# A change to a kernel

A Trainium2 kernel in raw Bass. Each change is traced through the code before it is run; then its result is given, and at the end why.

## The inputs

From the reference program:

~~~python
kernel_name = 'mk_cond_resid_d1_seqx_r4_586c96'
~~~

The reference program's inputs, by name, type and shape:

~~~text
x: float32 [128, 64, 1024]
cond_512: float32 [128, 128]
L0_cond_weights: float32 [4, 64, 64, 3]
L0_cond_biases: float32 [4, 64]
L0_cond_mod_w: float32 [4, 64, 128]
L0_cond_mod_b: float32 [4, 64]
~~~

## The kernel

This version passes the check below. Parts that the changes do not touch are left out, as marked.

~~~python
from contextlib import ExitStack
import concourse.bass as bass
from concourse import mybir
ALU = mybir.AluOpType
ACT = mybir.ActivationFunctionType
F32 = mybir.dt.float32
F32R = mybir.dt.float32r
B = 128
C = 64
NG = 4
NGR = B // NG
NC = NG * C
# ... lines 13 to 27 stand in the diff
ORDER = PROLOGUE + [x for b in range(B) for x in units_of(b)]
PLACE = {x: n for n, x in enumerate(ORDER)}
def build(nc, xin, xe, cw, a2, b1, q3, ed, wt, mwt, bb, st, eye, out):
    with ExitStack() as ctx:
        def sb(name, shape, dt=F32):
            return ctx.enter_context(nc.sbuf_tensor(name, shape, dt))
        def sem(name):
            return ctx.enter_context(nc.semaphore(name))
# ... lines 36 to 45 stand in the diff
        Q2f = sb("Q2f", [128, 3, NC])
        Q2h = sb("Q2h", [128, 3, NC], F32R)
        Q2l = sb("Q2l", [128, 2, NC], F32R)
        Q3f = sb("Q3f", [128, 2, NC])
        Q3h = sb("Q3h", [128, 2, NC], F32R)
        Q3l = sb("Q3l", [128, NC], F32R)
        ID = sb("ID", [128, NC])
        A2h = sb("A2h", [128, 512], F32R)
        A2l = sb("A2l", [128, 512], F32R)
        B1h = sb("B1h", [128, 6, 2, C], F32R)
        B1l = sb("B1l", [128, 6, 2, C], F32R)
        B1dh = sb("B1dh", [128, 3, 2, C], F32R)
        B1dl = sb("B1dl", [128, 3, 2, C], F32R)
        Ch = sb("Ch", [128, 4, 128], F32R)
# ... lines 60 to 67 stand in the diff
        AA = sb("AA", [128, 4, B])
        DD = sb("DD", [128, 4, B])
        RR = sb("RR", [128, 4, B])
        tmp = sb("tmp", [128, 4, B])
        kt = sb("kt", [128, B])
        D10 = sb("D10", [128, B])
        D10c = sb("D10c", [128, B])
        D21 = sb("D21", [128, B])
        D32 = sb("D32", [128, B])
        inv3 = sb("inv3", [128, B])
        b0z = sb("b0z", [128, B])
        cv = sb("cv", [128, B])
# ... lines 80 to 131 stand in the diff
            return eng.matmul(o, wl_, rh, start=False, stop=last)
        def lone_mm(eng, o, wh_, wl_, r, first, last):
            eng.matmul(o, wh_, r, start=first, stop=False)
            return eng.matmul(o, wl_, r, start=False, stop=last)
# ... lines 136 to 147 stand in the diff
            edge_at[(0, k)] = (0, k)
        for c in range(1, B // EC):
            for k in range(4):
                edge_at[(EC // NG * c - 5 + k, 3)] = (c, k)
        lo, hi = slice(0, 64), slice(64, 128)
# ... lines 153 to 202 stand in the diff
                sp.wait_ge(s_st[i], 16 * len(range(i, NQ, TR)))
        @block.tensor
        def _(pe):
            def conv(b):
# ... lines 207 to 225 stand in the diff
                if n >= NP:
                    pe.wait_ge(s_ce, n - NP + 1)
                def a_(o, p, d, first, last):
                    w = [t[:, 256 * p + 128 * d:256 * p + 128 * d + 128] for t in (A2h, A2l)]
                    if p == 0:
# ... lines 231 to 243 left out
                if u == 0:
                    pe.wait_ge(s_q3h, g + 1)
                    pe.wait_ge(s_q3l, 2 * g + 2)
# ... lines 247 to 250 left out
                    m = a_(o[0], 1, 1, True, True)
                elif u == 2:
                    pe.wait_ge(s_q2h, 2 * g + 2)
                    pe.wait_ge(s_q2l, 2 * g + 2)
                    b_(o[0], 0, 0, True, False)
# ... lines 256 to 261 stand in the diff
                    b_(o[0], 2, 1, False, False)
                    b_(o[0], 2, 2, False, True)
                    m = b_(o[1], 3, 2, True, True)
                elif u == 4:
                    pe.wait_ge(s_gh, 2 * g + 1)
                    pe.wait_ge(s_gl, 3 * g + 1)
# ... lines 268 to 270 left out
                elif u == 5:
                    pe.wait_ge(s_gh, 2 * g + 2)
                    pe.wait_ge(s_gl, 3 * g + 3)
# ... lines 274 to 280 left out
            def edge(c, k):
                pe.wait_ge(s_ed, 5 * c + k + 1)
# ... lines 283 to 289 left out
                elif k == 2:
                    for t in range(3):
                        m = pe.matmul(pe_[:, 0:10 * EC], E[:, 2, t, :], U[:, :, t:t + 10], start=t == 0, stop=t == 2)
                else:
                    for t in range(3):
                        m = pe.matmul(pe_[:, 0:4 * EC], E[:, 3, t, :], XB[:, :, t:t + 7:2], start=t == 0, stop=t == 2)
                m.then_inc(s_e, 1)
# ... lines 297 to 303 stand in the diff
            pe.wait_ge(s_sc, SC_SQ)
            for l in (0, 1, 3):
                m = pe.matmul(ps[:, l * 128:l * 128 + 128], WSQ[:, l, :], tmp[0:64, l, :], start=True, stop=True)
            m.then_inc(s_pp, 1)
# ... lines 308 to 317 stand in the diff
            pe.matmul(pe_[:, 0:128], WSM1[:].rearrange("p r i -> p (r i)"), tmp[0:64, 0, :], start=True, stop=True
                      ).then_inc(s_pp, 1)
            for x in PROLOGUE[9:]:
                unit(*x)
            pe.wait_ge(s_sc, SC_K2)
            pe.matmul(pe_[:, 0:128], WSM[:, 0, :], tmp[0:64, 1, :], start=True, stop=True).then_inc(s_pp, 1)
            pe.wait_ge(s_sc, SC_K3)
            pe.matmul(pe_[:, 0:128], WSM[:, 1, :], tmp[0:64, 3, :], start=True, stop=True).then_inc(s_pp, 1)
            for b in range(B):
                for x in units_of(b):
                    unit(*x)
                conv(b)
                if divmod(b, NG) in edge_at:
# ... lines 331 to 353 stand in the diff
                    act.wait_ge(s_c, cnt(g - 1, 1))
                act.copy(Q3h[:], Q3f[:]).then_inc(s_q3h, 1)
            def high(g, u):
                act.wait_ge(s_ce, cnt(g, u))
                if u < 2:
                    v = slice(0, 2) if u == 0 else slice(2, 3)
                    if g:
                        act.wait_ge(s_c, cnt(g - 1, 3))
                    act.copy(Q2h[:, v], Q2f[:, v]).then_inc(s_q2h, 1)
                elif u < 4:
                    v = slice(0, 2) if u == 2 else slice(2, 4)
                    if g:
                        act.wait_ge(s_c, cnt(g - 1, 6))
                    act.copy(Gh[:, v], Gf[:, v]).then_inc(s_gh, 1)
                else:
# ... lines 369 to 460 stand in the diff
                    pool.wait_ge(s_q2h, 2 * g + 1)
                    pool.tensor_tensor(Q2l[:], Q2f[:, 0:2], r32(Q2h[:, 0:2]), ALU.subtract).then_inc(s_q2l, 1)
# ... lines 463 to 469 stand in the diff
                    pool.tensor_tensor(Gl[:, 0:2], Gf[:, 0:2], r32(Gh[:, 0:2]), ALU.subtract).then_inc(s_gl, 1)
                elif u == 3:
# ... lines 472 to 513 stand in the diff
                    q3_low(g + 3)
                if b % Q == 1 and b > Q:
                    finish(b // Q - 1)
            finish(NQ - 1)
        @block.vector
        def _(dve):
            chain = [0]
            def link(ins):
                chain[0] += 1
                ins.then_inc(s_ch, 1)
                dve.wait_ge(s_ch, chain[0])
            def reached(ins):
                ins.then_inc(s_sc, 1)
            tt = dve.tensor_tensor
            bias = lambda l: BB[:, 0, l:l + 1]
# ... lines 529 to 534 stand in the diff
                src = pg[n % NP]
                two, lone = v3(src[:, :], 2), v3(src[:, 0:NC], 1)
                if u < 2:
                    if g:
                        dve.wait_ge(s_q2h, 2 * g - 1 + u)
                        dve.wait_ge(s_q2l, 2 * g - 1 + u)
                    if u == 0:
                        m = tt(v4(Q2f[:, 0:2]), two, bc2(gs(D21, g), 2, C), ALU.mult)
                    else:
                        m = tt(v4(Q2f[:, 2:3]), lone, bc2(gs(D21, g), 1, C), ALU.mult)
                elif u < 4:
                    if g:
                        dve.wait_ge(s_gh, 2 * g - 3 + u)
                        dve.wait_ge(s_gl, 3 * g - 2 if u == 2 else 3 * g)
# ... lines 549 to 570 stand in the diff
                if k == 0:
                    v = Y1[:, :, 0:7]
                    link(tt(v, pe_[:, 0:7 * EC].rearrange("p (b n) -> p b n", n=7), bc(b0z[:, cs], 7), ALU.add))
                    tt(ZE[lo, :, 1:8], v[lo], bc(D10[lo, cs], 7), ALU.mult)
                    tt(ZE[hi, :, 0:7], v[hi], bc(D10[hi, cs], 7), ALU.mult).then_inc(s_ed, 1)
                elif k == 1:
# ... lines 577 to 591 left out
                    m.then_inc(s_ed, 1)
                elif k == 2:
                    v = Y1[:, :, 0:10]
                    link(tt(v, pe_[:, 0:10 * EC].rearrange("p (b n) -> p b n", n=10), bc(DD[:, 2, cs], 10), ALU.mult))
                    for h, o in ((lo, 2), (hi, 0)):
                        m = dve.tensor_scalar(HH[h, :, o:o + 10], v[h], BB[h, 0, 2:3], None, ALU.add)
                    link(m)
# ... lines 599 to 605 stand in the diff
                    link(tt(v, pe_[:, 0:4 * EC].rearrange("p (b n) -> p b n", n=4), bc(DD[:, 3, cs], 4), ALU.mult))
                    for h, n, x in ((lo, 0, 1), (hi, 2, 4)):
                        for r, d in ((0, lo), (1, hi)):
                            m = dve.scalar_tensor_tensor(
                                out=EP[d, cs, n:n + 2], in0=v[h, :, r:r + 3:2], scalar=BB[h, 0, 3:4],
                                in1=XE[h, cs, x + r:x + r + 3:2], op0=ALU.add, op1=ALU.add)
                    m.then_inc(s_ed, 1)
            def newton(l):
                link(tt(tmp[:, l], RR[:, l], RR[:, l], ALU.mult))
                link(tt(tmp[:, l], tmp[:, l], AA[:, l], ALU.mult))
# ... lines 616 to 623 stand in the diff
            dve.wait_ge(s_pp, 1)
            link(tt(S[:], psv, bc(BB[:, 1, :], B), ALU.add))
            reached(tt(tmp[:, 2], S[:, 2], S[:, 2], ALU.mult))
            tt(tmp[:, 0:2], S[:, 0:2], S[:, 0:2], ALU.mult)
# ... lines 628 to 678 stand in the diff
            tt(WSM1[:], WSM1[:], w1(2), ALU.add)
            link(tt(WSM, WT[:, 2:4, 0], WT[:, 2:4, 1], ALU.add))
            tt(WSM, WSM, WT[:, 2:4, 2], ALU.add)
            reached(dve.tensor_scalar(tmp[:, 0], DD[:, 1], bias(0), None, ALU.mult))
# ... lines 683 to 685 left out
            dve.wait_ge(s_pp, 4)
# ... lines 687 to 692 left out
            dve.wait_ge(s_pp, 5)
            link(tt(kt[:], pe_[:, 0:128], DD[:, 2, :], ALU.mult))
            link(dve.tensor_scalar(kt[:], kt[:], bias(2), None, ALU.add))
            reached(tt(tmp[:, 3], kt[:], S[:, 3, :], ALU.mult))
            dve.wait_ge(s_pp, 6)
# ... lines 698 to 726 stand in the diff
        for r in range(2):
            for h in range(2):
                t = 2 * d + h - r
                if 0 <= t < 3: cw[r, :, d, h, :] = w[0, :, :, t]
                if 2 * d + h < 3: cw[r, :, 2 + d, h, :] = w[0, :, :, 2 * d + h]
    a2 = np.zeros((2, C, 8, C), f)
    for s in range(4):
        a2[:, :, 4 + s, :] = w[2, :, :, min(s, 2)]
# ... lines 735 to 744 stand in the diff
            q3[r, :, p, :] = w[3, :, :, min(2 * p + r, 2)].T
    ed = np.zeros((2, C, 4, 3, 2, C), f)
    for s in range(2):
        ed[s, :, :, :, s, :] = w.transpose(2, 0, 3, 1)
        ed[s, :, 1, :, s, :] = w[1].transpose(0, 2, 1)
    wt = w.transpose(2, 0, 3, 1)
    wt = np.stack([wt, wt], axis=3)
# ... lines 752 to 758 stand in the diff
_ORDER = ["xin", "xe", "cw", "a2", "b1", "q3", "ed", "wt", "mwt", "bb", "st", "eye"]
def kernel(x, cond_512, L0_cond_weights, L0_cond_biases, L0_cond_mod_w, L0_cond_mod_b):
    import numpy as np
    import concourse.bacc as bacc
    from concourse.bass_utils import run_bass_kernel_spmd
    d = layouts(*(np.asarray(a) for a in (x, cond_512, L0_cond_weights, L0_cond_biases, L0_cond_mod_w,
                                          L0_cond_mod_b)))
    nc = bacc.Bacc("TRN2", target_bir_lowering=False, num_devices=1)
    arrays = {f"in_{n}": d[n] for n in _ORDER}
    args = [nc.dram_tensor(f"in_{n}", d[n].shape, F32, kind="ExternalInput").ap() for n in _ORDER]
# ... lines 769 to 773 stand in the diff
~~~

## The check

Each version is built for the chip and then run in the instruction-level simulator with its race detector on. The run must end, and the outputs must be finite and agree with the reference within bounds. A version can fail by a data race, a semaphore race, a deadlock, NaN or inf, wrong values, a read of memory that it has not written, or a refusal by the build. The simulator fills memory that was never written with NaN and refuses most reads of bytes that still belong to an earlier tile. The race detector takes semaphore waits and drains, with what follows from them, as order. Queue order serves between TensorE's matmuls and transposes, except in the row-tile case below; on another engine it does not order a compute instruction's write after an earlier compute instruction's read, whatever the distance. It also counts as data races, when nothing orders them, two engines on one PSUM bank and 32-partition quadrant, reads included; two matmuls from different row tiles of one tiling mode into one bank and quadrant; and two Pool instructions in which different Q7 cores both read or both write the same 16 partitions, the cores being counted from each operand's start partition. A wait on an engine's compute instruction covers its earlier compute instructions. Most reads of SBUF or PSUM bytes last written under another tensor's name are refused, padding included.

## Change 1, to the kernel above

~~~diff
--- before.py
+++ after.py
@@ -13,15 +13,17 @@
 Q = 2
 NQ = B // Q
 L2 = 512
-XW = L2 + 4
+HW = L2 // 2 + 2
+XW = 3 * HW
 EC = 32
-XR = 4
-XH = 3
+XR = 3
+XH = 2
 TR = 3
-NP = 3
+NP = 4
+ND = 5
 EPS = 1e-8 * (C * 9)
 PROLOGUE = [(0, 0), (0, 1), (0, 2), (0, 3), (1, 0), (1, 1), (0, 4), (0, 5), (0, 6), (1, 2), (1, 3)]
-SLOTS = [[(1, 4), (2, 0), (2, 1)], [(1, 5), (1, 6)], [(2, 2)], [(2, 3)]]
+SLOTS = [[(1, 4), (1, 5), (1, 6)], [(2, 0), (2, 1)], [(2, 2)], [(2, 3)]]
 def units_of(b):
     g, i = divmod(b, NG)
     return [(g + d, u) for d, u in SLOTS[i] if g + d < NGR]
@@ -36,10 +38,11 @@
         X = sb("X", [128, XR, Q, XW])
         xh = sb("xh", [128, XH, Q, XW], F32R)
         xl = sb("xl", [128, XH, Q, XW], F32R)
+        M = sb("M", [128, 2, 256])
         T = sb("T", [128, TR, Q, L2])
-        Wf = sb("Wf", [128, 5, NC])
-        Wh = sb("Wh", [128, 2, 5 * NG, 2, C], F32R)
-        Wl = sb("Wl", [128, 2, 5 * NG, 2, C], F32R)
+        Wf = sb("Wf", [128, 8, NC])
+        W = sb("W", [128, 2, 7, 2, 2, NC], F32R)
+        Wx = sb("Wx", [128, 2, NC], F32R)
         Gf = sb("Gf", [128, 4, NC])
         Gh = sb("Gh", [128, 4, NC], F32R)
         Gl = sb("Gl", [128, 3, NC], F32R)
@@ -60,8 +63,6 @@
         Cl = sb("Cl", [128, 4, 128], F32R)
         q3s = sb("q3s", [128, 2, C])
         E = sb("E", [128, 4, 3, 128])
-        MW = sb("MW", [128, 4, 128])
-        ST = sb("ST", [128, B])
         BB = sb("BB", [128, 2, 4])
         EYE = sb("EYE", [128, C])
         S = sb("S", [128, 4, B])
@@ -80,52 +81,57 @@
         one = sb("one", [128, 1])
         XE = sb("XE", [128, B, 9])
         EP = sb("EP", [128, B, 4])
-        XS = sb("XS", [128, EC, 9])
         ZE = sb("ZE", [128, EC, 8])
         Y = sb("Y", [128, EC, 14])
         U = sb("U", [128, EC, 12])
         HH = sb("HH", [128, EC, 12])
-        XB = sb("XB", [128, EC, 9])
-        Y1 = sb("Y1", [128, EC, 13])
-        Y2 = sb("Y2", [128, EC, 12]); PAD = sb("PAD", [128, 4900])
         WSM1 = sb("WSM1", [64, 2, C])
+        WS = sb("WS", [64, 768])
         b1s = sb("b1s", [128, 14, C])
-        A2f = sb("A2f", [128, 512])
-        Cf = sb("Cf", [128, 4, 128])
         Tw = T[0:64].rearrange("p s q k -> p (s q k)")
         WT = Tw[:, 0:1536].rearrange("p (l t m) -> p l t m", l=4, t=3)
         SQ = Tw[:, 1536:3072].rearrange("p (l t m) -> p l t m", l=4, t=3)
-        WSQ = X[0:64, XR - 1, 0, 0:512].rearrange("p (l m) -> p l m", l=4)
-        WSM = X[0:64, XR - 1, 1, 0:256].rearrange("p (l m) -> p l m", l=2)
-        b1p = Wf[:].rearrange("p v n -> p (v n)")
-        b1w = b1s[:].rearrange("p s i -> p (s i)")
+        WSQ = WS[:, 0:512].rearrange("p (l m) -> p l m", l=4)
+        WSM = WS[:, 512:768].rearrange("p (l m) -> p l m", l=2)
+        flat = lambda t, a, e: t[:].rearrange("p a b -> p (a b)")[:, a:e]
+        MW = flat(Gf, 0, 512).rearrange("p (l m) -> p l m", l=4)
+        ST = flat(Gf, 512, 512 + B)
+        b1p = flat(Wf, 0, 14 * C)
+        A2f = flat(Wf, 1024, 1536)
+        Cf = flat(Wf, 1536, 2048).rearrange("p (d m) -> p d m", d=4)
+        b1w = flat(b1s, 0, 14 * C)
+        XS = flat(b1s, 0, 9 * EC).rearrange("p (b n) -> p b n", n=9)
+        XB = flat(b1s, 9 * EC, 18 * EC).rearrange("p (b n) -> p b n", n=9)
+        Y1 = flat(AA, 0, 13 * EC).rearrange("p (b n) -> p b n", n=13)
+        Y2 = flat(RR, 0, 12 * EC).rearrange("p (b n) -> p b n", n=12)
         def psum(name):
             return ctx.enter_context(nc.psum_tensor(name, [128, 512], F32))
         po = [psum("po0"), psum("po1")]
         pg = [psum(f"pg{i}") for i in range(NP)]
         pe_ = psum("pe")
         ps = psum("ps")
+        pm = [ps[:, 0:256], ps[:, 256:512]]
         s_in = {n: sem("i_" + n) for n in ("mwt", "st", "bb", "wt", "q3", "a2", "cw", "b1", "ed", "xe", "eye")}
         s_x = [sem(f"x{i}") for i in range(XR)]
         s_st = [sem(f"st{i}") for i in range(TR)]
         s_w = [sem("w0"), sem("w1")]
-        s_xh, s_xl = sem("xh"), sem("xl")
+        s_ab, s_xh, s_xl, s_mm, s_m, s_ws = sem("ab"), sem("xh"), sem("xl"), sem("mm"), sem("m"), sem("ws")
         s_o, s_t, s_fin = sem("o"), sem("t"), sem("fin")
         s_c, s_ce = sem("c"), sem("ce")
         s_q3f, s_q3h, s_q3l = sem("q3f"), sem("q3h"), sem("q3l")
         s_q2h, s_q2l, s_gh, s_gl, s_wh, s_wl = (sem(n) for n in ("q2h", "q2l", "gh", "gl", "wh", "wl"))
         s_id = sem("id")
         s_e, s_ed = sem("e"), sem("ed")
-        s_a2 = sem("a2l")
-        s_pp, s_ch, s_one, s_ms, s_sq, s_sc, s_k0, s_b1 = (
-            sem(n) for n in ("pp", "ch", "one", "ms", "sq", "sc", "k0", "b1"))
-        SC_SQ2, SC_A2, SC_SQ, SC_A, SC_D, SC_K1, SC_K2, SC_K3, SC_CV = range(1, 10)
-        K_A2, K_C, K_B1, K_B1D = 1, 2, 4, 8
+        s_a2, s_cl = sem("a2l"), sem("cl")
+        s_pp, s_ch, s_one, s_ms, s_sq, s_sc, s_k0, s_b1, s_bs = (
+            sem(n) for n in ("pp", "ch", "one", "ms", "sq", "sc", "k0", "b1", "bs"))
+        SC_SQ2, SC_A2, SC_SQ, SC_D32, SC_A, SC_D, SC_K1, SC_K2, SC_K3, SC_CV = range(1, 11)
+        K_A2, K_C, K_B1, K_B1D = 1, 2, 3, 4
         r32 = lambda ap: ap.bitcast(F32)
         def bc(ap, n):
             return ap.unsqueeze(2).to_broadcast([ap.shape[0], ap.shape[1], n])
         def bc2(ap, v, n):
-            return ap.unsqueeze(1).unsqueeze(3).to_broadcast([ap.shape[0], v, ap.shape[1], n])
+            return ap.unsqueeze(1).unsqueeze(2).to_broadcast([ap.shape[0], v, n, ap.shape[1]])
         def split_mm(eng, o, wh_, wl_, rh, rl, first, last):
             eng.matmul(o, wh_, rh, start=first, stop=False)
             eng.matmul(o, wh_, rl, start=False, stop=False)
@@ -136,12 +142,9 @@
         def lone_low(eng, h, f):
             return eng.tensor_tensor(h, f, r32(h), ALU.subtract)
         gs = lambda ap, g: ap[:, g * NG:(g + 1) * NG]
-        v3 = lambda ap, v: ap.rearrange("p (v b o) -> p v b o", v=v, b=NG)
-        v4 = lambda ap: ap.rearrange("p v (b o) -> p v b o", b=NG)
-        def wv(t, g, v):
-            if t is Wf:
-                return t[:, v].rearrange("p v (b o) -> p (v b) o", b=NG)
-            return t[:, g % 2, v.start * NG:v.stop * NG, 0, :]
+        v3 = lambda ap, v: ap.rearrange("p (v o b) -> p v o b", v=v, b=NG)
+        v4 = lambda ap: ap.rearrange("p v (o b) -> p v o b", b=NG)
+        q3b = lambda: q3s[:].unsqueeze(3).to_broadcast([128, 2, C, NG])
         cnt = lambda g, u: PLACE[g, u] + 1
         edge_at = {}
         for k in range(4):
@@ -153,50 +156,50 @@
         block = ctx.enter_context(nc.Block())
         @block.sync
         def _(sp):
-            for n, dst, src in (("mwt", MW[:], mwt.rearrange("p (l m) -> p l m", l=4)),
+            for n, dst, src in (("mwt", MW, mwt.rearrange("p (l m) -> p l m", l=4)),
+                                ("b1", b1w[:, 2 * C:6 * C], b1),
                                 ("bb", BB[:], bb.rearrange("p (k l) -> p k l", k=2)),
-                                ("b1", b1w, b1),
                                 ("q3", q3s[:], q3.rearrange("p (k o) -> p k o", k=2)),
                                 ("eye", EYE[:], eye)):
                 sp.dma_start(dst, src).then_inc(s_in[n], 16)
             def load(n):
                 if n >= XR:
                     sp.wait_ge(s_xl, n - XR + 1)
-                sp.dma_start(X[:, n % XR], xin[n * Q:(n + 1) * Q].rearrange("b p k -> p b k")
+                sp.dma_start(X[:, n % XR, :, 0:2 * HW], xin[n * Q:(n + 1) * Q].rearrange("b p k -> p b k")
                              ).then_inc(s_x[n % XR], 16)
             def store(n):
                 sp.wait_ge(s_fin, n + 1)
                 sp.dma_start(out[n * Q:(n + 1) * Q].rearrange("b p k -> p b k"), T[:, n % TR]
                              ).then_inc(s_st[n % TR], 16)
             def cross(g, part):
-                sp.wait_ge(s_wh, 2 * g + part + 1)
-                sp.wait_ge(s_wl, 2 * g + part + 1)
-                a, e = (0, 2) if part == 0 else (2, 5)
-                f = min(e, 4)
-                for t in (Wh, Wl):
-                    w = r32(t[:, g % 2])
-                    sp.dma_start(w[hi, a * NG:e * NG, 1, :], w[lo, a * NG:e * NG, 0, :]).then_inc(s_w[g % 2], 16)
-                    sp.dma_start(w[lo, (a + 1) * NG:(f + 1) * NG, 1, :], w[hi, a * NG:f * NG, 0, :]
-                                 ).then_inc(s_w[g % 2], 16)
-            for n in range(XR - 1):
+                w = r32(W[:, g % 2])
+                if part == 0:
+                    sp.wait_ge(s_wh, 4 * g + 2)
+                    sp.wait_ge(s_wl, 4 * g + 2)
+                    sp.dma_start(w[hi, 0:5, :, 1], w[lo, 0:5, :, 0]).then_inc(s_w[g % 2], 16)
+                    sp.dma_start(w[lo, 1:5, :, 1], w[hi, 0:4, :, 0]).then_inc(s_w[g % 2], 16)
+                    sp.dma_start(w[lo, 5, :, 1], w[hi, 0, :, 0]).then_inc(s_w[g % 2], 16)
+                else:
+                    sp.wait_ge(s_wh, 4 * g + 4)
+                    sp.wait_ge(s_wl, 4 * g + 4)
+                    sp.dma_start(w[hi, 5:7, :, 1], w[lo, 5:7, :, 0]).then_inc(s_w[g % 2], 16)
+                    sp.dma_start(w[lo, 6, :, 1], r32(Wx[hi])).then_inc(s_w[g % 2], 16)
+            for n in range(XR):
                 load(n)
             sp.dma_start(XE[:], xe).then_inc(s_in["xe"], 16)
             cross(0, 0)
             cross(0, 1)
-            sp.wait_ge(s_sc, SC_CV)
-            load(XR - 1)
             for g in range(NGR):
                 n = NG // Q * g
                 if n + XR < NQ:
                     load(n + XR)
+                if n:
+                    store(n - 1)
                 if g + 1 < NGR:
                     cross(g + 1, 0)
-                if n:
-                    store(n - 1)
+                    cross(g + 1, 1)
                 if n + 1 + XR < NQ:
                     load(n + 1 + XR)
-                if g + 1 < NGR:
-                    cross(g + 1, 1)
                 store(n)
             store(NQ - 1)
             for i in range(TR):
@@ -207,19 +210,25 @@
                 g, i = divmod(b, NG)
                 n, q = divmod(b, Q)
                 if i == 0:
-                    pe.wait_ge(s_wh, 2 * g + 2)
-                    pe.wait_ge(s_wl, 2 * g + 2)
-                    pe.wait_ge(s_w[g % 2], 8 * 16 * (g // 2 + 1))
+                    pe.wait_ge(s_wh, 4 * g + 4)
+                    pe.wait_ge(s_wl, 4 * g + 4)
+                    pe.wait_ge(s_w[g % 2], 16 * ND * (g // 2 + 1))
                 if q == 0:
                     pe.wait_ge(s_xh, n + 1)
                     pe.wait_ge(s_xl, n + 1)
+                def part(o, blocks, x):
+                    for j, v in enumerate(blocks):
+                        w = [W[:, g % 2, v, t].rearrange("p r (o b) -> p (r o) b", b=NG)[:, :, i] for t in range(2)]
+                        m = split_mm(pe, o, w[0], w[1], *[t[:, n % XH, q, x + j:x + j + 256] for t in (xh, xl)],
+                                     j == 0, j == len(blocks) - 1)
+                    return m
+                if b >= 2:
+                    pe.wait_ge(s_m, b - 1)
+                part(pm[b % 2], (5, 6, 4), HW).then_inc(s_mm, 1)
                 if b >= 2:
                     pe.wait_ge(s_t, b - 1)
-                for j in range(5):
-                    w = [t[:, g % 2, j * NG + i].rearrange("p r o -> p (r o)") for t in (Wh, Wl)]
-                    m = split_mm(pe, po[b % 2][:, :], w[0], w[1], xh[:, n % XH, q, j:j + L2], xl[:, n % XH, q, j:j + L2],
-                                 j == 0, j == 4)
-                m.then_inc(s_o, 1)
+                part(po[b % 2][:, 0:256], (0, 2, 4), 0)
+                part(po[b % 2][:, 256:512], (1, 3), 2 * HW).then_inc(s_o, 1)
             def unit(g, u):
                 n = PLACE[g, u]
                 o = [pg[n % NP][:, 0:NC], pg[n % NP][:, NC:2 * NC]]
@@ -256,6 +265,8 @@
                     b_(o[0], 0, 1, False, True)
                     b_(o[1], 1, 0, True, False)
                     b_(o[1], 1, 1, False, False)
+                    if g == 0:
+                        pe.wait_ge(s_b1, 2)
                     m = b_(o[1], 1, 2, False, True)
                 elif u == 3:
                     b_(o[0], 2, 0, True, False)
@@ -297,7 +308,7 @@
             for n in ("mwt", "st"):
                 pe.wait_ge(s_in[n], 16)
             for l in range(4):
-                m = pe.matmul(ps[:, l * 128:l * 128 + 128], MW[:, l, :], ST[:, :], start=True, stop=True)
+                m = pe.matmul(ps[:, l * 128:l * 128 + 128], MW[:, l, :], ST, start=True, stop=True)
             m.then_inc(s_pp, 1)
             pe.wait_ge(s_sc, SC_SQ2)
             pe.matmul(ps[:, 256:384], WSQ[:, 2, :], tmp[0:64, 2, :], start=True, stop=True).then_inc(s_pp, 1)
@@ -308,10 +319,10 @@
             pe.wait_ge(s_a2, 1)
             for x in PROLOGUE[:2]:
                 unit(*x)
-            pe.wait_ge(s_b1, 8)
+            pe.wait_ge(s_b1, 1)
             for x in PROLOGUE[2:6]:
                 unit(*x)
-            pe.wait_ge(s_sc, SC_D)
+            pe.wait_ge(s_cl, 1)
             for x in PROLOGUE[6:9]:
                 unit(*x)
             pe.wait_ge(s_sc, SC_K1)
@@ -331,23 +342,21 @@
                     edge(*edge_at[divmod(b, NG)])
         @block.scalar
         def _(act):
-            for n, dst, src in (("st", ST[:], st),
-                                ("wt", WT, wt.rearrange("p (l t m) -> p l t m", l=4, t=3)),
-                                ("a2", A2f[:], a2), ("cw", Cf[:], cw.rearrange("p (d m) -> p d m", d=4)),
+            for n, dst, src in (("st", ST, st), ("wt", WT, wt.rearrange("p (l t m) -> p l t m", l=4, t=3)),
+                                ("a2", A2f, a2), ("cw", Cf, cw.rearrange("p (d m) -> p d m", d=4)),
                                 ("ed", E[:], ed.rearrange("p (l t m) -> p l t m", l=4, t=3))):
                 act.dma_start(dst, src).then_inc(s_in[n], 16)
             def x_high(n):
-                act.wait_ge(s_x[n % XR], 16 * (n // XR + 1))
+                act.wait_ge(s_ab, 2 * n + 2)
                 if n >= XH:
                     act.wait_ge(s_o, Q * (n - XH + 1))
                 act.copy(xh[:, n % XH], X[:, n % XR]).then_inc(s_xh, 1)
-            def t_out(b):
-                n = b // Q
-                act.wait_ge(s_o, b + 1)
-                if b % Q == 0 and n >= TR:
-                    act.wait_ge(s_st[n % TR], 16 * (n // TR))
-                act.activation(T[:, n % TR, b % Q], po[b % 2][:, :], ACT.Identity,
-                               bias=cv[:, b:b + 1], scale=DD[:, 3, b:b + 1]).then_inc(s_t, 1)
+            def m_out(b):
+                act.wait_ge(s_mm, b + 1)
+                if b >= 2:
+                    act.wait_ge(s_t, b - 1)
+                act.activation(M[:, b % 2, :], pm[b % 2], ACT.Identity,
+                               bias=cv[:, b:b + 1], scale=DD[:, 3, b:b + 1]).then_inc(s_m, 1)
             def q3_high(g):
                 act.wait_ge(s_q3f, g + 1)
                 if g:
@@ -369,92 +378,97 @@
                     v = slice(0, 2) if u == 4 else slice(2, 5)
                     if g >= 2:
                         act.wait_ge(s_o, NG * (g - 1))
-                    act.copy(wv(Wh, g, v), wv(Wf, g, v)).then_inc(s_wh, 1)
+                    act.copy(W[:, g % 2, v, 0, 0], Wf[:, v]).then_inc(s_wh, 1)
+            def sums_high(g):
+                act.wait_ge(s_ws, 2 * g + 1)
+                act.copy(W[:, g % 2, 5:7, 0, 0], Wf[:, 5:7]).then_inc(s_wh, 1)
+                act.wait_ge(s_ws, 2 * g + 2)
+                if g:
+                    act.wait_ge(s_w[(g - 1) % 2], 16 * ND * ((g - 1) // 2 + 1))
+                act.copy(Wx[:, 0], Wf[:, 7]).then_inc(s_wh, 1)
             act.wait_ge(s_one, 1)
             act.activation(one[:], one[:], ACT.Sqrt)
             act.wait_ge(s_in["wt"], 16)
+            act.activation(SQ[:, 2], WT[:, 2], ACT.Square).then_inc(s_sq, 1)
             act.activation(SQ[:, 0:2], WT[:, 0:2], ACT.Square)
             act.activation(SQ[:, 3], WT[:, 3], ACT.Square).then_inc(s_sq, 1)
             act.wait_ge(s_in["a2"], 16)
-            act.copy(A2h[:], A2f[:]).then_inc(s_k0, 1)
+            act.copy(A2h[:], A2f).then_inc(s_k0, 1)
             act.wait_ge(s_in["cw"], 16)
-            act.copy(Ch[:], Cf[:]).then_inc(s_k0, 1)
+            act.copy(Ch[:], Cf).then_inc(s_k0, 1)
             act.wait_ge(s_sc, SC_A2)
             act.activation(RR[:, 2, :], AA[:, 2, :], ACT.Sqrt).then_inc(s_sq, 1)
+            act.wait_ge(s_bs, 6)
+            act.copy(B1h[:, :, 0, :], b1s[:, 0:11:2, :])
+            act.copy(B1h[:, :, 1, :], b1s[:, 2:13:2, :]).then_inc(s_k0, 1)
             q3_high(0)
             act.wait_ge(s_sc, SC_A)
             act.activation(RR[:, 0:2, :], AA[:, 0:2, :], ACT.Sqrt)
             act.activation(RR[:, 3, :], AA[:, 3, :], ACT.Sqrt).then_inc(s_sq, 1)
-            act.wait_ge(s_b1, 6)
-            for h in range(2):
-                act.copy(B1h[:, :, h, :], b1s[:, 2 * h:2 * h + 11:2, :]).then_inc(s_k0, 1)
-            for h in range(2):
-                for r in range(2):
-                    a, p = 2 + 2 * h + r, slice(64 * r, 64 * r + 64)
+            for r in range(2):
+                p = slice(64 * r, 64 * r + 64)
+                for h in range(2):
+                    a = 2 + 2 * h + r
                     act.copy(B1dh[p, 0:2, h, :], b1s[p, a:a + 5:4, :])
-                    act.copy(B1dh[p, 2, h, :], b1s[p, 10 + r, :]).then_inc(s_k0, 1)
+                m = act.copy(B1dh[p, 2, :, :], b1s[p, 10 + r, :].unsqueeze(1).to_broadcast([64, 2, C]))
+            m.then_inc(s_k0, 1)
             high(0, 0)
             high(0, 1)
+            q3_high(1)
             x_high(0)
             high(0, 2)
-            q3_high(1)
             high(0, 3)
             high(1, 0)
             high(1, 1)
             high(0, 4)
             high(0, 6)
-            x_high(1)
+            sums_high(0)
+            q3_high(2)
             high(1, 2)
             high(1, 3)
-            q3_high(2)
+            x_high(1)
+            act.wait_ge(s_sc, SC_CV)
             for b in range(B):
                 g, i = divmod(b, NG)
-                if b == 0:
-                    act.wait_ge(s_sc, SC_CV)
-                else:
-                    t_out(b - 1)
-                if b % Q == 0 and b // Q + 2 < NQ:
-                    x_high(b // Q + 2)
+                if b % Q == 0 and b and b // Q + 1 < NQ:
+                    x_high(b // Q + 1)
                 for x in units_of(b):
                     if x[1] != 5:
                         high(*x)
+                m_out(b)
+                if i == 0 and g + 1 < NGR:
+                    sums_high(g + 1)
                 if i == 3 and g + 3 < NGR:
                     q3_high(g + 3)
-            t_out(B - 1)
         @block.gpsimd
         def _(pool):
             pool.memset(one[:], 1.0).then_inc(s_one, 1)
+            pool.memset(b1w[:, 0:2 * C], 0.0)
+            pool.memset(b1w[:, 6 * C:14 * C], 0.0)
+            pool.memset(b1p, 0.0).then_inc(s_ms, 1)
             for d in range(2):
-                pool.memset(r32(Wh[0:64, d, 0:NG, 1, :]), 0.0)
-                pool.memset(r32(Wl[0:64, d, 0:NG, 1, :]), 0.0)
-            pool.memset(b1p[:, 0:14 * C], 0.0)
+                pool.memset(r32(W[lo, d, 0, :, 1]), 0.0)
             for t in (ZE, Y, U, HH):
-                last = pool.memset(t[:], 0.0)
-            last.then_inc(s_ms, 1)
-            pool.wait_ge(s_ms, 1)
-            pool.wait_ge(s_in["b1"], 16)
-            src, dst = b1w, b1p
-            for n in range(1, 7):
-                a, e = 2 * C, (6 + n) * C
-                pool.tensor_tensor(dst[:, a:e], src[:, a:e], src[:, a - C:e - C], ALU.add).then_inc(s_b1, 1)
-                pool.wait_ge(s_b1, n)
-                src, dst = dst, src
-            pool.wait_ge(s_k0, K_B1)
-            for h in range(2):
-                m = pool.tensor_tensor(B1l[:, :, h, :], b1s[:, 2 * h:2 * h + 11:2, :], r32(B1h[:, :, h, :]),
-                                       ALU.subtract)
-            m.then_inc(s_b1, 1)
+                m = pool.memset(t[:], 0.0)
+            m.then_inc(s_ms, 1)
+            pool.wait_ge(s_ms, 2)
+            def x_parts(n):
+                pool.wait_ge(s_x[n % XR], 16 * (n // XR + 1))
+                x = X[:, n % XR]
+                pool.tensor_tensor(x[:, :, 2 * HW:3 * HW], x[:, :, 1:HW + 1], x[:, :, HW:2 * HW], ALU.subtract
+                                   ).then_inc(s_ab, 1)
+                pool.wait_ge(s_ab, 2 * n + 1)
+                pool.tensor_tensor(x[:, :, 0:HW], x[:, :, 0:HW], x[:, :, HW:2 * HW], ALU.subtract).then_inc(s_ab, 1)
             def q3_full(g):
                 if g:
                     pool.wait_ge(s_q3h, g)
                     pool.wait_ge(s_q3l, 2 * g)
-                pool.tensor_tensor(v4(Q3f[:]), q3s[:].unsqueeze(2).to_broadcast([128, 2, NG, C]),
-                                   bc2(gs(D32, g), 2, C), ALU.mult).then_inc(s_q3f, 1)
+                pool.tensor_tensor(v4(Q3f[:]), q3b(), bc2(gs(D32, g), 2, C), ALU.mult).then_inc(s_q3f, 1)
             def q3_low(g):
                 pool.wait_ge(s_q3h, g + 1)
                 pool.tensor_tensor(Q3l[:], Q3f[:, 0, :], r32(Q3h[:, 0, :]), ALU.subtract).then_inc(s_q3l, 1)
                 pool.wait_ge(s_q3l, 2 * g + 1)
-                lone_low(pool, Q3h[64:128, 1, :], Q3f[64:128, 1, :]).then_inc(s_q3l, 1)
+                lone_low(pool, Q3h[hi, 1, :], Q3f[hi, 1, :]).then_inc(s_q3l, 1)
                 pool.wait_ge(s_q3l, 2 * g + 2)
             def low(g, u):
                 if u == 0:
@@ -463,7 +477,7 @@
                 elif u == 1:
                     pool.wait_ge(s_q2h, 2 * g + 2)
                     pool.wait_ge(s_q2l, 2 * g + 1)
-                    lone_low(pool, Q2h[64:128, 2, :], Q2f[64:128, 2, :]).then_inc(s_q2l, 1)
+                    lone_low(pool, Q2h[hi, 2, :], Q2f[hi, 2, :]).then_inc(s_q2l, 1)
                     pool.wait_ge(s_q2l, 2 * g + 2)
                 elif u == 2:
                     pool.wait_ge(s_gh, 2 * g + 1)
@@ -472,42 +486,54 @@
                     pool.wait_ge(s_gh, 2 * g + 2)
                     pool.tensor_tensor(Gl[:, 2], Gf[:, 2], r32(Gh[:, 2]), ALU.subtract).then_inc(s_gl, 1)
                     pool.wait_ge(s_gl, 3 * g + 2)
-                    lone_low(pool, Gh[64:128, 3, :], Gf[64:128, 3, :]).then_inc(s_gl, 1)
+                    lone_low(pool, Gh[hi, 3, :], Gf[hi, 3, :]).then_inc(s_gl, 1)
                     pool.wait_ge(s_gl, 3 * g + 3)
             def identity(g):
                 if g:
                     pool.wait_ge(s_ce, cnt(g - 1, 5))
-                pool.tensor_tensor(ID[:].rearrange("p (b o) -> p b o", b=NG), EYE[:].unsqueeze(1).to_broadcast([128, NG, C]),
-                                   bc(inv3[:, g * NG:(g + 1) * NG], C), ALU.mult).then_inc(s_id, 1)
+                pool.tensor_tensor(ID[:].rearrange("p (o b) -> p o b", b=NG), EYE[:].unsqueeze(2).to_broadcast([128, C, NG]),
+                                   gs(inv3, g).unsqueeze(1).to_broadcast([128, C, NG]), ALU.mult).then_inc(s_id, 1)
+            def sums(g):
+                pool.wait_ge(s_ce, cnt(g, 5))
+                if g:
+                    pool.wait_ge(s_wh, 4 * g)
+                    pool.wait_ge(s_wl, 4 * g)
+                pool.tensor_tensor(Wf[:, 5:7], Wf[:, 0:4:2], Wf[:, 1:4:2], ALU.add).then_inc(s_ws, 1)
+                pool.tensor_tensor(Wf[:, 7], Wf[:, 1], Wf[:, 2], ALU.add).then_inc(s_ws, 1)
             def finish(n):
                 pool.wait_ge(s_t, Q * (n + 1))
                 pool.wait_ge(s_ed, 5 * (n * Q // EC) + 5)
                 e = T[:, n % TR, :, :]
-                pool.tensor_copy(e[:, :, 0:2], EP[:, n * Q:(n + 1) * Q, 0:2])
-                pool.tensor_copy(e[:, :, L2 - 2:L2], EP[:, n * Q:(n + 1) * Q, 2:4]).then_inc(s_fin, 1)
-            q3_low(0)
-            low(0, 0)
-            low(0, 1)
+                pool.tensor_copy(e[:, :, 0:257:256], EP[:, n * Q:(n + 1) * Q, 0:2])
+                pool.tensor_copy(e[:, :, 255:512:256], EP[:, n * Q:(n + 1) * Q, 2:4]).then_inc(s_fin, 1)
+            pool.wait_ge(s_k0, K_C)
+            pool.tensor_tensor(Cl[:], Cf, r32(Ch[:]), ALU.subtract).then_inc(s_cl, 1)
+            x_parts(0)
+            pool.wait_ge(s_sc, SC_D32)
             q3_full(1)
             q3_low(1)
-            low(0, 2)
-            low(0, 3)
             pool.wait_ge(s_sc, SC_D)
             pool.wait_ge(s_in["eye"], 16)
             identity(0)
             low(1, 0)
             low(1, 1)
+            sums(0)
             q3_full(2)
             q3_low(2)
             low(1, 2)
             low(1, 3)
+            x_parts(1)
+            x_parts(2)
             for b in range(B):
                 g, i = divmod(b, NG)
                 if i == 0 and g + 1 < NGR:
                     identity(g + 1)
+                    sums(g + 1)
                 for x in units_of(b):
                     if x[1] < 4:
                         low(*x)
+                if b % Q == 0 and b and b // Q + 2 < NQ:
+                    x_parts(b // Q + 2)
                 if i == 2 and g + 3 < NGR:
                     q3_full(g + 3)
                 if i == 3 and g + 3 < NGR:
@@ -529,6 +555,17 @@
             def x_low(n):
                 dve.wait_ge(s_xh, n + 1)
                 tt(xl[:, n % XH], X[:, n % XR], r32(xh[:, n % XH]), ALU.subtract).then_inc(s_xl, 1)
+            def t_out(b):
+                n, q = divmod(b, Q)
+                dve.wait_ge(s_m, b + 1)
+                dve.wait_ge(s_o, b + 1)
+                if q == 0 and n >= TR:
+                    dve.wait_ge(s_st[n % TR], 16 * (n // TR))
+                dve.scalar_tensor_tensor(out=T[:, n % TR, q].rearrange("p (e k) -> p e k", e=2),
+                                         in0=po[b % 2][:, :].rearrange("p (e k) -> p e k", e=2),
+                                         scalar=DD[:, 3, b:b + 1],
+                                         in1=M[:, b % 2, :].unsqueeze(1).to_broadcast([128, 2, 256]),
+                                         op0=ALU.mult, op1=ALU.add).then_inc(s_t, 1)
             def full(g, u):
                 n = PLACE[g, u]
                 dve.wait_ge(s_c, n + 1)
@@ -549,22 +586,28 @@
                     m = tt(v4(Gf[:, 2 * u - 4:2 * u - 2]), two, bc2(gs(D10c, g), 2, C), ALU.mult)
                 elif u < 6:
                     if g:
-                        dve.wait_ge(s_wh, 2 * g - 5 + u)
+                        dve.wait_ge(s_wh, 4 * g)
+                        dve.wait_ge(s_ws, 2 * g)
                     m = tt(v4(Wf[:, 2 * u - 8:2 * u - 6]), two, bc2(gs(S[:, 0], g), 2, C), ALU.mult)
                     if u == 5:
                         link(m)
                         dve.wait_ge(s_id, g + 1)
-                        m = tt(Wf[0:64, 2], Wf[0:64, 2], ID[0:64], ALU.add)
+                        m = tt(Wf[lo, 2], Wf[lo, 2], ID[lo], ALU.add)
                 else:
                     m = tt(v4(Wf[:, 4:5]), lone, bc2(gs(S[:, 0], g), 1, C), ALU.mult)
                 m.then_inc(s_ce, 1)
             def w_low(g, part):
                 v = slice(0, 2) if part == 0 else slice(2, 5)
-                dve.wait_ge(s_wh, 2 * g + part + 1)
-                tt(wv(Wl, g, v), wv(Wf, g, v), r32(wv(Wh, g, v)), ALU.subtract).then_inc(s_wl, 1)
+                dve.wait_ge(s_wh, 4 * g + part + 1)
+                tt(W[:, g % 2, v, 1, 0], Wf[:, v], r32(W[:, g % 2, v, 0, 0]), ALU.subtract).then_inc(s_wl, 1)
+            def sums_low(g):
+                dve.wait_ge(s_wh, 4 * g + 3)
+                tt(W[:, g % 2, 5:7, 1, 0], Wf[:, 5:7], r32(W[:, g % 2, 5:7, 0, 0]), ALU.subtract).then_inc(s_wl, 1)
+                dve.wait_ge(s_wh, 4 * g + 4)
+                tt(Wx[hi, 1], Wf[hi, 7], r32(Wx[hi, 0]), ALU.subtract).then_inc(s_wl, 1)
             def edge_in(c):
                 cs = slice(c * EC, (c + 1) * EC)
-                tt(XS[:], XE[:, cs, :], bc(S[:, 0, cs], 9), ALU.mult).then_inc(s_ed, 1)
+                tt(XS, XE[:, cs, :], bc(S[:, 0, cs], 9), ALU.mult).then_inc(s_ed, 1)
             def edge(c, k):
                 cs = slice(c * EC, (c + 1) * EC)
                 dve.wait_ge(s_e, 4 * c + k + 1)
@@ -599,7 +642,7 @@
                     link(tt(Y1[:, :, 0:11], HH[:, :, 1:12], HH[:, :, 0:11], ALU.add))
                     link(tt(Y2[:, :, 0:10], Y1[:, :, 1:11], Y1[:, :, 0:10], ALU.add))
                     link(tt(Y1[:, :, 0:9], Y2[:, :, 1:10], Y2[:, :, 0:9], ALU.add))
-                    dve.scalar_tensor_tensor(out=XB[:], in0=Y1[:, :, 0:9], scalar=0.125, in1=bc(S[:, 3, cs], 9),
+                    dve.scalar_tensor_tensor(out=XB, in0=Y1[:, :, 0:9], scalar=0.125, in1=bc(S[:, 3, cs], 9),
                                              op0=ALU.mult, op1=ALU.mult).then_inc(s_ed, 1)
                 else:
                     v = Y1[:, :, 0:4]
@@ -616,8 +659,15 @@
                 link(dve.tensor_scalar(tmp[:, l], tmp[:, l], -0.5, 1.5, ALU.mult, ALU.add))
                 link(tt(DD[:, l], tmp[:, l], RR[:, l], ALU.mult))
             psv = ps[:, :].rearrange("p (l b) -> p l b", l=4)
-            dve.wait_ge(s_in["wt"], 16)
-            link(tt(SQ[:, 2], WT[:, 2], WT[:, 2], ALU.mult))
+            dve.wait_ge(s_in["b1"], 16)
+            dve.wait_ge(s_ms, 1)
+            src, dst = b1w, b1p
+            for n in range(1, 7):
+                a, e = 2 * C, (6 + n) * C
+                tt(dst[:, a:e], src[:, a:e], src[:, a - C:e - C], ALU.add).then_inc(s_bs, 1)
+                dve.wait_ge(s_bs, n)
+                src, dst = dst, src
+            dve.wait_ge(s_sq, 1)
             link(tt(WSQ[:, 2, :], SQ[:, 2, 0], SQ[:, 2, 1], ALU.add))
             tt(WSQ[:, 2, :], WSQ[:, 2, :], SQ[:, 2, 2], ALU.add)
             dve.wait_ge(s_in["bb"], 16)
@@ -628,51 +678,69 @@
             tt(tmp[:, 3], S[:, 3], S[:, 3], ALU.mult)
             dve.wait_ge(s_pp, 2)
             reached(dve.tensor_scalar(AA[:, 2], psv[:, 2], EPS, None, ALU.add))
-            dve.wait_ge(s_sq, 1)
+            dve.wait_ge(s_sq, 2)
             tt(WSQ[:, 0:2], SQ[:, 0:2, 0], SQ[:, 0:2, 1], ALU.add)
             link(tt(WSQ[:, 3], SQ[:, 3, 0], SQ[:, 3, 1], ALU.add))
             tt(WSQ[:, 0:2], WSQ[:, 0:2], SQ[:, 0:2, 2], ALU.add)
             reached(tt(WSQ[:, 3], WSQ[:, 3], SQ[:, 3, 2], ALU.add))
-            dve.wait_ge(s_sq, 2)
+            tt(D21[:], S[:, 1], S[:, 2], ALU.mult)
+            dve.wait_ge(s_sq, 3)
             link(dve.reciprocal(RR[:, 2], RR[:, 2]))
             newton(slice(2, 3))
-            link(tt(D32[:], DD[:, 2], S[:, 3], ALU.mult))
+            reached(tt(D32[:], DD[:, 2], S[:, 3], ALU.mult))
+            dve.wait_ge(s_sc, SC_D32)
             dve.wait_ge(s_in["q3"], 16)
-            tt(v4(Q3f[:]), q3s[:].unsqueeze(2).to_broadcast([128, 2, NG, C]), bc2(gs(D32, 0), 2, C), ALU.mult
-               ).then_inc(s_q3f, 1)
-            dve.wait_ge(s_k0, K_C)
-            tt(A2l[:], A2f[:], r32(A2h[:]), ALU.subtract).then_inc(s_a2, 1)
-            tt(Cl[:], Cf[:], r32(Ch[:]), ALU.subtract)
-            link(tt(D21[:], S[:, 1], S[:, 2], ALU.mult))
+            tt(v4(Q3f[:]), q3b(), bc2(gs(D32, 0), 2, C), ALU.mult).then_inc(s_q3f, 1)
+            dve.wait_ge(s_k0, K_A2)
+            tt(A2l[:], A2f, r32(A2h[:]), ALU.subtract).then_inc(s_a2, 1)
+            dve.wait_ge(s_q3h, 1)
+            tt(Q3l[:], Q3f[:, 0, :], r32(Q3h[:, 0, :]), ALU.subtract).then_inc(s_q3l, 1)
+            lone_low(dve, Q3h[hi, 1, :], Q3f[hi, 1, :]).then_inc(s_q3l, 1)
             dve.wait_ge(s_pp, 3)
             dve.tensor_scalar(AA[:, 0:2], psv[:, 0:2], EPS, None, ALU.add)
             reached(dve.tensor_scalar(AA[:, 3], psv[:, 3], EPS, None, ALU.add))
+            dve.wait_ge(s_k0, K_B1)
+            tt(B1l[:, :, 0, :], b1s[:, 0:11:2, :], r32(B1h[:, :, 0, :]), ALU.subtract)
+            tt(B1l[:, :, 1, :], b1s[:, 2:13:2, :], r32(B1h[:, :, 1, :]), ALU.subtract).then_inc(s_b1, 1)
             full(0, 0)
             full(0, 1)
             dve.wait_ge(s_k0, K_B1D)
-            for h in range(2):
-                for r in range(2):
-                    a, p = 2 + 2 * h + r, slice(64 * r, 64 * r + 64)
+            for r in range(2):
+                p = slice(64 * r, 64 * r + 64)
+                for h in range(2):
+                    a = 2 + 2 * h + r
                     tt(B1dl[p, 0:2, h, :], b1s[p, a:a + 5:4, :], r32(B1dh[p, 0:2, h, :]), ALU.subtract)
-                    m = tt(B1dl[p, 2, h, :], b1s[p, 10 + r, :], r32(B1dh[p, 2, h, :]), ALU.subtract)
+                m = tt(B1dl[p, 2, :, :], b1s[p, 10 + r, :].unsqueeze(1).to_broadcast([64, 2, C]), r32(B1dh[p, 2, :, :]),
+                       ALU.subtract)
             m.then_inc(s_b1, 1)
-            dve.wait_ge(s_sq, 3)
-            link(dve.reciprocal(RR[:], RR[:]))
+            dve.wait_ge(s_q2h, 1)
+            tt(Q2l[:], Q2f[:, 0:2], r32(Q2h[:, 0:2]), ALU.subtract).then_inc(s_q2l, 1)
+            dve.wait_ge(s_q2h, 2)
+            lone_low(dve, Q2h[hi, 2, :], Q2f[hi, 2, :]).then_inc(s_q2l, 1)
+            dve.wait_ge(s_sq, 4)
+            link(dve.reciprocal(RR[:, 0:2], RR[:, 0:2]))
             newton(slice(0, 2))
             link(dve.scalar_tensor_tensor(out=D10c[:], in0=DD[:, 0], scalar=1.0 / 32.0, in1=DD[:, 1],
                                           op0=ALU.mult, op1=ALU.mult))
             full(0, 2)
+            full(0, 3)
+            dve.wait_ge(s_gh, 1)
+            tt(Gl[:, 0:2], Gf[:, 0:2], r32(Gh[:, 0:2]), ALU.subtract).then_inc(s_gl, 1)
+            dve.wait_ge(s_gh, 2)
+            tt(Gl[:, 2], Gf[:, 2], r32(Gh[:, 2]), ALU.subtract).then_inc(s_gl, 1)
+            lone_low(dve, Gh[hi, 3, :], Gf[hi, 3, :]).then_inc(s_gl, 1)
+            link(dve.reciprocal(RR[:, 3], RR[:, 3]))
             newton(slice(3, 4))
             reached(tt(inv3[:], AA[:, 3], DD[:, 3], ALU.mult))
-            full(0, 3)
             full(1, 0)
             full(1, 1)
-            x_low(0)
             full(0, 4)
-            w_low(0, 0)
             full(0, 5)
             full(0, 6)
+            w_low(0, 0)
             w_low(0, 1)
+            x_low(0)
+            sums_low(0)
             dve.wait_ge(s_in["ed"], 16)
             w1 = lambda t: E[0:64, 1, t, 0:64].unsqueeze(1).to_broadcast([64, 2, C])
             link(tt(WSM1[:], w1(0), w1(1), ALU.add))
@@ -698,29 +766,32 @@
             link(tt(cv[:], pe_[:, 0:128], DD[:, 3, :], ALU.mult))
             reached(dve.tensor_scalar(cv[:], cv[:], bias(3), None, ALU.add))
             dve.wait_ge(s_in["xe"], 16)
-            dve.wait_ge(s_ms, 1)
+            dve.wait_ge(s_ms, 2)
             edge_in(0)
             for b in range(B):
                 g, i = divmod(b, NG)
-                if b % Q == 0 and b // Q + 2 < NQ:
-                    x_low(b // Q + 2)
+                if b:
+                    t_out(b - 1)
                 for x in units_of(b):
                     full(*x)
+                if b % Q == 0 and b and b // Q + 1 < NQ:
+                    x_low(b // Q + 1)
                 if i == 0 and g + 1 < NGR:
                     w_low(g + 1, 0)
-                if i == 1 and g + 1 < NGR:
                     w_low(g + 1, 1)
+                    sums_low(g + 1)
                 if (g, i) in edge_at:
                     c, k = edge_at[g, i]
                     edge(c, k)
                     if k == 3 and c + 1 < B // EC:
                         edge_in(c + 1)
+            t_out(B - 1)
 def layouts(x, cond_512, w, bia, mw, mb):
     import numpy as np
     f = np.float32
     B, C, L = x.shape
     xp = np.zeros((B, C, L + 8), f); xp[:, :, 4:L + 4] = x
-    xin = np.ascontiguousarray(xp.reshape(B, C, L // 2 + 4, 2).transpose(0, 3, 1, 2)).reshape(B, 128, L // 2 + 4)
+    xin = np.ascontiguousarray(xp.reshape(B, C, HW, 2, 2).transpose(0, 4, 1, 3, 2)).reshape(B, 128, 2 * HW)
     xe = np.concatenate([xp[:, :, 3:12], xp[:, :, L - 4:L + 5]], axis=1).transpose(1, 0, 2)
     cw = np.zeros((2, C, 4, 2, C), f)
     for d in range(2):
@@ -735,10 +806,10 @@
     for s in range(4):
         for r in range(2):
             if 0 <= s - r < 3: a2[r, :, s, :] = w[2, :, :, s - r]
-    b1 = np.zeros((2, C, 14, C), f)
-    for s in range(-2, 12):
+    b1 = np.zeros((2, C, 4, C), f)
+    for s in range(4):
         for r in range(2):
-            if 0 <= s - r < 3: b1[r, :, s + 2, :] = w[1, :, :, 2 - (s - r)].T
+            if 0 <= s - r < 3: b1[r, :, s, :] = w[1, :, :, 2 - (s - r)].T
     q3 = np.zeros((2, C, 2, C), f)
     for p in range(2):
         for r in range(2):
@@ -752,7 +823,7 @@
     mwt = np.stack([mw.transpose(2, 0, 1)] * 2, axis=2)
     bb = np.stack([bia.T, mb.T], axis=1)
     bb = np.concatenate([bb, bb], axis=0)
-    out = dict(xin=xin, xe=xe, cw=cw.reshape(128, 512), a2=a2.reshape(128, 512), b1=b1.reshape(128, 14 * 64),
+    out = dict(xin=xin, xe=xe, cw=cw.reshape(128, 512), a2=a2.reshape(128, 512), b1=b1.reshape(128, 4 * 64),
                q3=q3.reshape(128, 128), ed=ed.reshape(128, 12 * 128), wt=wt.reshape(64, 12 * 128),
                mwt=mwt.reshape(128, 512), bb=bb.reshape(128, 8), st=cond_512.T, eye=np.eye(128, C, dtype=f))
     return {k: np.ascontiguousarray(v) for k, v in out.items()}
@@ -769,5 +840,5 @@
     out = nc.dram_tensor("out_0", (B, 128, L2), F32, kind="ExternalOutput").ap()
     build(nc, *args, out)
     r = run_bass_kernel_spmd(nc, [arrays], core_ids=[0])
-    o = r.results[0]["out_0"].reshape(B, 2, C, L2).transpose(0, 2, 3, 1).reshape(B, C, 2 * L2)
+    o = r.results[0]["out_0"].reshape(B, 2, C, 2, L2 // 2).transpose(0, 2, 4, 3, 1).reshape(B, C, 2 * L2)
     return np.ascontiguousarray(o)
~~~

### Trace

1. Hunks in order.
- Constants: `HW`=258, `XW`=774, `XR`=3, `XH`=2, `NP`=4, `ND`=5; slot 0 now holds (g+1,4..6).
- Buffers: new `M`, `W`, `Wx`, `WS`; `Wf` grows to 8 rows; `MW`, `ST` alias `Gf`; `b1p`, `A2f`, `Cf` alias `Wf`; `XS`, `XB` alias `b1s`; `Y1`, `Y2` alias `AA`, `RR`.
- PSUM: `pm` is the two halves of `ps`. New semaphores `s_ab`, `s_mm`, `s_m`, `s_ws`, `s_cl`, `s_bs`; `SC_*` and `K_*` renumbered; column order becomes (o b).
- Sync: shorter loads, `cross` with 5 DMAs.
- TensorE: `conv` in three parts, into `pm[b % 2]` and `po[b % 2]`.
- ScalarE: `m_out`, `sums_high`, reordered prologue.
- Pool: memsets, `x_parts`, `sums`, `Cl`.
- VectorE: `t_out`, `sums_low`, the `b1` recurrence, group 0 low parts.
- Host layouts: `xin`, `b1`, output.

2. PSUM space. `po0`, `po1`, four `pg`, `pe`, `ps`: 8 tensors of [128, 512] fp32, 2 KiB per partition each. That is exactly 8 banks and fits. `pm[0]` (bytes 0 to 1023) and `pm[1]` (bytes 1024 to 2047) lie in one bank, on all 128 partitions.

3. SBUF per partition, in bytes. `X` 18576, `xh` and `xl` 24768, `M` 2048, `T` 12288, `Wf` 8192, `W` 2·7·2·2·256·4 = 57344, `Wx` 2048: 125264. `Gf`/`Gh`/`Gl` 11264, Q2 8192, Q3 5120, `ID` 1024, A2 4096, B1 6144, B1d 3072, `Ch`/`Cl` 4096, `q3s` 512, `E` 6144, `BB` 32, `EYE` 256: 49952. Five [4,B] tensors 10240, eight [B] tensors 4096, `one` 4, `XE` 4608, `EP` 2048, `ZE`/`Y`/`U`/`HH` 5888, `WSM1` 512, `WS` 3072, `b1s` 3584: 34052. Total 209268 B, against about 208 KiB as the Trainium skill's "SBUF — State Buffer" gives it. The margin is about 3,500 B before padding, which is tight but inside.

4. The new bank sharing. The writer is `part(pm[b % 2], (5, 6, 4), HW).then_inc(s_mm, 1)`, preceded by `if b >= 2: pe.wait_ge(s_m, b - 1)`. The reader is `m_out(b)`: `act.wait_ge(s_mm, b + 1)`, then the activation reads `pm[b % 2]` and increments `s_m` to b+1.
- b=0: TensorE writes `pm[0]`, `s_mm`=1, and `m_out(0)` becomes ready.
- b=1: TensorE writes `pm[1]` with no `s_m` wait.
- b=2: the wait `s_m`≥1 covers `m_out(0)` only, while `m_out(1)` reads `pm[1]`.
- b=65: waits `s_m`≥64, covering `m_out(63)` but not `m_out(64)`.
- b=127: waits `s_m`≥126, not 127.

The waits guard the same half two trips back. The question is whether something else orders `m_out(b-1)` against the write of trip b.

5. TensorE waits between `conv(0)` and the `pm[1]` write.
- `edge(0,0)` waits `s_ed`≥1, from `edge_in(0)`, which VectorE issues before its loop.
- The units of b=1 are (2,0) at place 14 and (2,1) at place 15. They wait `s_ce`≥11 and ≥12, from `full(1,3)` and `full(1,4)`. `full(1,4)` is in VectorE's trip b=0, which has no `t_out`.
- (2,0) waits `s_q3h`≥3, from the prologue's `q3_high(2)`, and `s_q3l`≥6, from Pool's prologue.
- `conv(1)` has b=1, i=1 and q=1, so it has no waits of its own.

On ScalarE, `m_out(0)` stands behind `high(1,4)` and `high(1,6)`, and none of these waits follows from it. Lines 231 to 243 are left out and belong to `unit`.

6. A trip whose branch of `unit` is printed. At b=3 the unit is (2,3) at place 17, waiting `s_ce`≥14, from `full(1,6)` in trip 0. The printed `u == 3` branch has no wait. `conv(3)` waits `s_m`≥2, which is `m_out(1)`. The `s_t`≥2 wait comes after the `pm` part and covers only `t_out(1)`. `edge(0,2)` waits `s_ed`≥3, from VectorE's `edge(0,1)` in trip 1, before `t_out(2)` in trip 3. So `m_out(2)` reading `pm[0]` and `conv(3)` writing `pm[1]` have no order. The Trainium skill's "PSUM — Partial Sum Buffer" states that two engines on one bank and quadrant collide even at disjoint columns, and the check counts this as a data race. The gap exists on every schedule and recurs in each group.

7. Accumulation flags in `ps`. Each `part` opens with `start` at j=0 and closes before the next one opens. The clear touches bits, not data, so `pm[0]` keeps its values. In `po[b % 2]` the two groups run in sequence; no sum is lost. The prologue reads of `psv` precede `SC_K1`, which TensorE waits on before any `conv`.

8. `po` and `M`. `t_out(b)` waits `s_m`≥b+1 and `s_o`≥b+1. TensorE rewrites `po[b % 2]` after `s_t`≥b−1, and `m_out` rewrites `M[:, b % 2]` after the same count. The two `po` tensors are separate banks, so this pair closes.

9. Aliases in `Wf`. `b1p` is columns 0 to 895, `A2f` 1024 to 1535 (rows 4, 5), `Cf` 1536 to 2047 (rows 6, 7); they are disjoint, and all carry the name `Wf`. `full(0,6)` overwrites row 4 after unit (0,6), which follows `pe.wait_ge(s_a2, 1)`, so the reads of `A2f` are done. `sums(0)` writes rows 5 to 7 after `s_ce`≥cnt(0,5), which follows unit (0,5) and `pe.wait_ge(s_cl, 1)`; that orders the `Cl` read of `Cf`. `full(0,2)` overwrites `MW` after `dve.wait_ge(s_pp, 1)`.

10. The `b1` recurrence. The DMA fills columns 128 to 383, and the memsets cover 0 to 127 and 384 to 895. For n=1, a:e = 128:448 reads 64 to 447; for n=6, e=768. VectorE waits `s_in["b1"]` and `s_ms`≥1. After six swaps the result is in `b1w`, read after `s_bs`≥6. Every byte read is written.

11. Counts. `s_wh` per group: `high(g,4)`, `high(g,6)` and two in `sums_high` give 4. `s_wl`: two `w_low` and two in `sums_low` give 4. `cross` issues 3+2 DMAs, matching `ND`=5 and 80 per use. `W[lo, :, 1]` is written at v=0 by the memset, v=1 to 4 and 5 by part 0, and v=6 from `Wx[hi]`; `hi` gets 0 to 6. `s_sc` has one new `reached` (D32), at fourth position as `SC_D32` says. `s_k0` and `s_sq` each reach 4.

12. Group 0 low parts on VectorE. `lone_low(dve, Q3h[hi, 1, :], ...)` follows a read of `Q3h[:, 0, :]`, a different row. `Q2h` row 2 and `Gh` row 3 are likewise apart from the rows read just before, so no write follows an unordered read.

13. `X` ring. `x_parts(n)` separates its read of `x[1:HW+1]` from the in-place write by `s_ab`≥2n+1. `x_high` waits 2n+2, and `load(n)` waits `s_xl`≥n−2. Column reads end at 516+1+256 = 773, inside 774. The s_ab chain shows no cycle: `x_parts(3)` at b=2 needs `x_low(0)` only.

14. Weighing. Space fits narrowly, the prologue aliases are ordered and the counts agree. A build refusal over padding or the strided `W` operand remains a smaller possibility. The certain fault is the shared bank `ps`: TensorE writes one half under `pe.wait_ge(s_m, b - 1)` while ScalarE's read of the other half is not covered. It is expected first at `conv(1)` against `m_out(0)`, at the latest at `conv(3)` against `m_out(2)`. The forecast is a PSUM bank conflict reported as a data race.

Verdict before the run: it fails with a data race (chance of passing: 4 in 100).

### Result

The version failed with a data race.

~~~text
PsumBankConflict: PSUM bank conflict (core 0): PE WRITE(ps) and the earlier Activation READ(ps) both use PSUM bank 7, partitions 0-31, and nothing orders them: the earlier instruction is Activation instruction #42 and engine PE is only synchronized with Activation instructions through #39.
Prior Instruction I-6583 : ACT Activation wait:S[mm]>=1 out=[dt.float32@M_set:[[512, 128], [1, 256]]] in=[dt.float32@ps_set:[[512, 128], [1, 256]], dt.float32@cv_set:[[128, 128], [1, 1]], dt.float32@DD_set+384:[[512, 128], [1, 1]], 0] func=ActivationFunctionType.Identity  update:S[m]++1
Current Instruction I-811 :  PE Matmult out=[dt.float32@ps_set+256:[[512, 128], [1, 256]]] in=[dt.float32r@xh_set+1032:[[3096, 128], [1, 256]], dt.float32r@W_set+5121:[[14336, 128], [4, 128]]] start_tensor_calc=True stop_tensor_calc=False tile_size=(128, 128) tile_position=(0, 0) 
~~~

## Trying a fix

Steps 4 and 5 found this fault: bank 7 is `ps`; the unordered pair is `m_out(0)` (Activation #42, waiting for mm 1) and `conv(1)`'s first matmul at `ps`+256. Here its write is made to follow the previous trip's read, as `po` and `pg` occupy the other banks.

~~~diff
--- before.py
+++ after.py
@@ -223,6 +223,6 @@
                                      j == 0, j == len(blocks) - 1)
                     return m
-                if b >= 2:
-                    pe.wait_ge(s_m, b - 1)
+                if b:
+                    pe.wait_ge(s_m, b)
                 part(pm[b % 2], (5, 6, 4), HW).then_inc(s_mm, 1)
                 if b >= 2:
~~~

The wait for `s_m` at least b covers `m_out(b - 1)`, and `s_mm` already orders each read after its write, so both directions on bank 7 close. No space or count changes. `m_out(b - 1)` needs only `conv(b - 1)` and work of trips before b, so no cycle appears. The remaining risk is a later race or wrong value in the rearranged weights or loads, which the early stop may have hidden. Chance of passing: 77 in 100.

The patched version passed the check.

The run confirms that the wait on `s_m` ≥ b orders the two engines on `ps` and that no deadlock or second fault followed; the patched version was not run on a chip. The patch cures the fault. It gives up the overlap of `m_out(b - 1)` with the `pm` part of `conv(b)`. Running the two `po` parts first, with the wait then before the `pm` part, could keep some overlap; no run tested that. The cause's "the other banks" omits `pe`, which holds one.

## Why change 1 failed

The rule that decides the case comes from the Trainium skill, "PSUM — Partial Sum Buffer": two engines on one bank and quadrant collide even at disjoint columns. A chip would be harmed when the two overlap (status 1004, wrong reads; not run). Before the change, `ps` served only the prologue, ordered by `s_pp` and `s_sc`, and the loop alternated between the whole banks `po0` and `po1`.

The trace in hindsight. Steps 4 and 5 decided it, and step 14 named the reported pair. One word of step 13 is too narrow: `x_parts(3)` does not need `x_low(0)` "only", since the sync engine issues `load(3)` behind `cross(0, 1)`, which waits `s_wl`≥4 from `sums_low(0)`; its finding of no cycle stands. Step 1 calls the loads shorter, which is false of `load(n)`: it moved 516 columns per batch element before (`XW` = 512 + 4) and moves 516 after (`2 * HW`); the row of `X` became longer. Nothing later rests on it. Step 5 rested on the left-out lines of `unit`; the message shows that they add no order between this pair. The doubts in steps 3 and 14 on SBUF padding and the strided `W` operand are settled for the build, which accepted the kernel, and the patched version passed with both unchanged.

To carry over. When a change double-buffers a matmul output as two column halves of one PSUM bank, check the waits by bank: the write of trip b and the other engine's read of trip b−1 must be ordered, here by making the write follow the read, or each half needs its own bank.
